# A change to a kernel

A Trainium2 kernel in raw Bass. Each change is traced through the code before it is run; then its result is given, and at the end why.

## The inputs

From the reference program:

~~~python
kernel_name = 'mk_metaformer_d2_conv_nchw384_r4_8709e0'
~~~

The reference program's inputs, by name, type and shape:

~~~text
x: float32 [4, 96, 56, 56]
L0_conv_w_v: float32 [96, 1, 3, 3]
L0_conv_b_v: float32 [96]
L0_conv_w_q: float32 [96, 1, 3, 3]
L0_conv_b_q: float32 [96]
L0_conv_w_k: float32 [96, 1, 3, 3]
L0_conv_b_k: float32 [96]
L0_conv_w_off1: float32 [96, 1, 3, 3]
L0_conv_b_off1: float32 [96]
L0_conv_ln_g: float32 [96]
L0_conv_ln_b: float32 [96]
L0_conv_w_off2: float32 [2, 96]
L0_conv_w_out: float32 [96, 96]
L0_ffn_gate_w: float32 [96, 4]
L0_ffn_gate_b: float32 [4]
L0_ffn_w1: float32 [4, 96, 384]
L0_ffn_b1: float32 [4, 384]
L0_ffn_w2: float32 [4, 384, 96]
L0_ffn_b2: float32 [4, 96]
L1_conv_w77: float32 [96, 1, 7, 7]
L1_conv_b77: float32 [96]
L1_conv_w53: float32 [96, 1, 5, 3]
L1_conv_b53: float32 [96]
L1_conv_w35: float32 [96, 1, 3, 5]
L1_conv_b35: float32 [96]
L1_conv_w7w: float32 [96, 1, 1, 7]
L1_conv_w7h: float32 [96, 1, 7, 1]
L1_conv_w5w: float32 [96, 1, 1, 5]
L1_conv_w5h: float32 [96, 1, 5, 1]
L1_ffn_gate_w: float32 [96, 4]
L1_ffn_gate_b: float32 [4]
L1_ffn_w1: float32 [4, 96, 384]
L1_ffn_b1: float32 [4, 384]
L1_ffn_w2: float32 [4, 384, 96]
L1_ffn_b2: float32 [4, 96]
~~~

## The kernel

This version passes the check below. Parts that the changes do not touch are left out, as marked.

~~~python
import math
from collections import namedtuple
from contextlib import ExitStack
import concourse.bass as bass
from concourse import mybir
F32 = mybir.dt.float32
F32R = mybir.dt.float32r
I32 = mybir.dt.int32
U32 = mybir.dt.uint32
ALU = mybir.AluOpType
ACT = mybir.ActivationFunctionType
AX_X = mybir.AxisListType.X
NB, C, SIDE = 4, 96, 56
PIX = SIDE * SIDE
KSIDE = SIDE // 2
POINTS = KSIDE * KSIDE
E, HID = 4, 384
SCALE = 32 ** -0.5
SUB = 2 * SIDE
NSUB = 4
TILE = NSUB * SUB
TILES = PIX // TILE
SUBS = TILES * NSUB
CHUNKS = E * HID // 128
CPE = HID // 128
G = 3
Q = 4
QPIX = PIX // Q
QROWS = SIDE // Q
QPTS = POINTS // Q
HPTS = QPTS // 2
GQ = 2 * Q
VBLK = QPIX // SUB
YCOL = QPIX // 2
PAD_A, PAD_C = 1, 3
ROWS_A = QROWS + 2 * PAD_A
CG = 6
CGROUPS = C // CG
BAND = QROWS + 2 * PAD_C
BANDS = Q
BANDPIX = QROWS * SIDE
K_IN, K_OUT = CG * BAND, CG * QROWS
XCOLS = BANDS * SIDE
T_OWN, T_PIX, T_ATT = 4, 5, 7
FILLS = CGROUPS // 2
FILL_STEP, FILL_CHUNK, FILL_PITCH, FILL_MM = 4, 2, 7, 3
LN_C_EPS, LN_T_EPS, TOPK_EPS = 1e-6, 1e-5, 1e-9
LN_EPS = {"c": LN_C_EPS, "f": LN_T_EPS}
PARTS = 4
HID_RING, H_BANKS, Y_BANKS = 4, 2, 2
XRING = 8
CEN = 3
SPLIT_SLOTS = (4, 5, 6, 7)
LAG = {4: 3, 5: 3, 6: 3, 7: 3}
DEPTH = {4: 3, 5: 4, 6: 4, 7: 4}
FFN = [(0, 0), (0, 1), (0, 2), (1, 0), (0, 3), (1, 1), (1, 2), (1, 3)]
# ... lines 57 to 63 stand in the diff
              (-1, 3): [("a0", 6), ("a1", 0)], (-1, 4): [("a1", 1), ("a1", 2)], (-1, 5): [("a1", 3)],
# ... lines 65 to 71 stand in the diff
LEAD_ADD = {(11, "combine1"): (0, 1), (11, "combine2"): (2,), (11, "combine3"): (3,), (12, "normalize0"): (4,),
            (12, "combine1"): (5,), (12, "combine2"): (6,), (12, "combine3"): (7,)}
ON_PE = {0: ("off", "query", "key", "query"), 1: ("off", "key")}
TAPS_OF = {"value": 0, "key": 1, "off": 2, "query": 3}
STEPS = [(-1, p) for p in range(LEAD)] + [(slot, p) for slot in range(SLOTS) for p in range(TILES)]
Job = namedtuple("Job", "n place kind image tile norm step")
JOBS, PLACED = {}, []
for _slot, _p in STEPS:
    if _slot < 0 or (_slot, _p) in START_JOBS:
        _todo = [what and (what[0][0], int(what[0][1]), what[1]) for what in START_JOBS.get((_slot, _p), [])]
    elif _p <= 2:
        _todo = [(*NORM_SLOT[_slot], 2 * _p + i) for i in (1, 2)] if _slot in NORM_SLOT else []
    elif _p <= 5:
        _todo = [("f", _slot + 1, 2 * _p - 6 + i) for i in (0, 1)] if _slot + 1 < SLOTS else []
    else:
        _todo = [("f", _slot + 1, 6)] if _slot + 1 < SLOTS else []
        _todo += [(*NORM_SLOT[_slot + 1], 0)] if _slot + 1 in NORM_SLOT else []
    JOBS[_slot, _p] = []
    for _place, (_kind, _image, _tile) in [(i, what) for i, what in enumerate(_todo) if what]:
        _job = Job(len(PLACED), _place, "f" if _kind == "f" else "c", _image, _tile,
                   None if _kind == "f" else (_kind, _image), (_slot, _p))
        PLACED.append(_job)
        JOBS[_slot, _p].append(_job)
DEEP = 5
EARLY = [(0, 1), (1, 2), (2, 4), (4, 7), (7, 10)]
EARLY_JOBS = EARLY[-1][1]
LATE, LATE_FIRST = {}, {}
for _i, _step in enumerate(STEPS):
    LATE_FIRST[_step] = [job for job in JOBS[STEPS[_i - 1]] if job.place == 0 and 0 < _i <= DEEP]
    LATE[_step] = [job for job in JOBS[STEPS[_i - 1]] if job.place == 1] if _i > 0 else []
DIRECT = (0, 3)
GATE_TILES = ((0, 4), (4, TILES))
GATE_STEP = {(-1, LEAD - 2): (0, 0), (0, 0): (0, 1),
             **{(slot, TILES - 2 + part): (slot + 1, part) for slot in range(SLOTS - 1) for part in range(2)}}
GATE_TURN = {after: GATE_STEP[step] for step, after in zip(STEPS, STEPS[1:]) if step in GATE_STEP and after != (0, 0)}
GATE_TURN[-1, LEAD - 1] = 0, 0
def deep(job):
    return job.step[0] < 0 and job.step[1] < DEEP
def ffn_slot(slot):
    return slot if slot >= 0 else None
def attn_stages(slot, p):
# ... lines 113 to 125 stand in the diff
        if 0 <= i < FILLS * FILL_PITCH:
            return b, i // FILL_PITCH, i % FILL_PITCH
    return None, None, None
def metaformer_kernel(nc, a, out):
    with ExitStack() as ctx:
        def sb(name, shape, dt=F32):
            return ctx.enter_context(nc.sbuf_tensor(name, shape, dt))
        def bank(name):
            return ctx.enter_context(nc.psum_tensor(name, [128, 512], F32))
        def sem(name):
            return ctx.enter_context(nc.semaphore(name))
        def scratch(name, shape):
            return nc.dram_tensor(name, shape, F32, kind="Internal").ap()
        norm = {"a": scratch("norm_a", (NB, C, (SIDE + 2 * PAD_A) * SIDE)),
                "c": scratch("norm_c", (NB, SIDE + 2 * PAD_C, C, SIDE))}
        pad = {"a": PAD_A, "c": PAD_C}
        x_in = a["x"].rearrange("b c h w -> b c (h w)")
        x_attn = scratch("x_attn", (NB + 1, C, PIX))[1:NB + 1]
        x_ffn0 = scratch("x_ffn0", (NB + 1, C, PIX))[1:NB + 1]
        x_conv = scratch("x_conv", (NB + 1, C, PIX))[1:NB + 1]
        x_out = out.rearrange("b c h w -> b c (h w)")
        value_pairs = [scratch(f"value_pairs{b}", (PIX + 1, 2, C)) for b in range(NB)]
        wc_dram = scratch("wc_dram", (C, 49))
        bc_dram = scratch("bc_dram", (C,))
        gates_dram = scratch("gates_dram", (SLOTS + 1, E * PIX))[1:SLOTS + 1]
        ln_src = {"a": x_in, "c": x_ffn0}
        ffn_src = [(x_attn, x_conv)[l][b] for l, b in FFN]
        ffn_dst = [(x_ffn0, x_out)[l][b] for l, b in FFN]
        ident = sb("ident", [128, 128])
        q_mask = sb("q_mask", [128, Q])
        ref_pos = sb("ref_pos", [HPTS, 2 * GQ])
        minus_half = sb("minus_half", [128, GQ])
        w1h0_at = nc.sbuf_base
        w1h0_mem = sb("w1h0", [128, E * HID], F32R)
        w1h = [w1h0_mem[0:C, :], sb("w1h1", [C, E * HID], F32R)]
        w1l = [sb(f"w1l{l}", [C, E * HID], F32R) for l in range(2)]
        w2_0_at = nc.sbuf_base
        w2_0 = sb("w2_0", [128, CHUNKS, C])
        kv = sb("kv", [128, G, 128])
        ln_gb = sb("ln_gb", [HPTS, 2, C])
        w_off2 = sb("w_off2", [HPTS, 2, C])
        w_out = sb("w_out", [C, C])
        to_quarters = sb("to_quarters", [32, 128])
        zeros = sb("zeros", [128, PAD_C * SIDE])
        w2 = [w2_0, sb("w2_1", [128, CHUNKS, C])]
# ... lines 171 to 178 left out
        CONV_W = sum(math.prod(shape) for shape in conv_w.values())
        all_w = sb("all_w", [128, CONV_W])
        def views(tile):
            at, parts = 0, []
            for shape in conv_w.values():
                n = math.prod(shape)
                names = "xyz"[:len(shape)]
                parts.append(tile[:, at:at + n].rearrange(
# ... lines 187 to 191 left out
        pick = sb("pick", [CG * 7, K_IN + CG * (QROWS - 1)])
        taps_cd = sb("taps_cd", [CG * 7, CGROUPS * 7])
        group_of = sb("group_of", [K_IN, CG])
# ... lines 195 to 206 left out
        hidden.append(sb("hidden3", [128, TILE]))
# ... lines 208 to 216 left out
        parts = [slice(first * NSUB, last * NSUB) for first, last in GATE_TILES]
        subs = [some.stop - some.start for some in parts]
# ... lines 219 to 262 left out
        for mem, g0, n in ((toep_own, 0, T_OWN), (pix_mem, T_OWN, T_PIX), (kon_mem, T_OWN + T_PIX, T_ATT)):
            toep_parts.append((g0, n, mem[0:K_IN, 0:n * 7 * K_OUT].rearrange("p (t c r) -> p t c r", c=CG, r=QROWS)))
# ... lines 265 to 347 left out
        xq_direct = sem("xq_direct")
        a_step = sem("a_step")
        pool_diag_set = sem("pool_diag_set")
        diag_set = sem("diag_set")
        cv_full = sem("cv_full")
        cv_free = sem("cv_free")
        at_full = sem("at_full")
        at_free = sem("at_free")
        o_step = sem("o_step")
        o_var = sem("o_var")
        o_scale = sem("o_scale")
        o_gelu = sem("o_gelu")
        o_tanh = sem("o_tanh")
        o_index = sem("o_index")
        values_st = sem("values_st")
        gathered = [sem(f"gathered{r}") for r in range(2)]
        val_done = sem("val_done")
        xres_ld = sem("xres_ld")
        attn_st = [sem(f"attn_st{q}") for q in range(Q)]
        acc_ld = [sem(f"acc_ld{i}") for i in range(PARTS)]
        xt_ld = sem("xt_ld")
        conv_st = [sem(f"conv_st{b}") for b in range(NB)]
        A_PARTS = [("value",), ("value", "query")] + [("value", "off", "key", "query")] * (NB - 2)
        A_AT, A_END = [], []
        for parts_on_dve in A_PARTS:
            at = A_END[-1] if A_END else 0
            A_AT.append({name: at + G * 9 * i for i, name in enumerate(parts_on_dve)})
            A_END.append(at + G * 9 * len(parts_on_dve))
        CV_AT = {}
        for b, names in ON_PE.items():
            for i, name in enumerate(names):
                CV_AT.setdefault((b, name), []).append(sum(G * len(ON_PE[image]) for image in range(b)) + G * i)
        CV_END = [sum(G * len(ON_PE[image]) for image in range(b + 1)) for b in ON_PE]
        OFF_RUNS = 7
        AT_USES = 2 + VBLK + 2 + 1 + G + 2 * Q
        AT_KEY, AT_KV, AT_M2, AT_Y = 2 + VBLK, 4 + VBLK, 5 + VBLK, 5 + VBLK + G
        AT_OFF = [0 if b in ON_PE else VBLK for b in range(NB)]
        AT_VAL = [2 if b in ON_PE else 0 for b in range(NB)]
        GEN_RO = 4
        GEN = -(-QROWS // GEN_RO)
        GEN_STEP = {(1, 3): 0, (3, 3): 1}
        at_order = [("attn", 0), ("attn", 1), ("attn", 2), ("gen", 0), ("conv", 0), ("attn", 3), ("gen", 1),
                    ("conv", 1), ("conv", 2), ("conv", 3)]
        at_size = {"attn": AT_USES, "gen": GEN, "conv": FILLS}
        AT = {user: sum(at_size[kind] for kind, _ in at_order[:i]) for i, user in enumerate(at_order)}
# ... lines 393 to 399 stand in the diff
        LEAD_APPLY, LEAD_BACK, LEAD_MOVE, LEAD_SCORES, LEAD_LATE_MOVE = (3, 8), 8, 9, 10, 2
        OFF_TAKE = {(0, 0, 2): (0,), (0, 0, 5): (1,), (0, 0, 6): (2,), (1, 1, 2): (0, 1, 2)}
        QUERY_CONV = {(0, 9): (0, 0), (0, 10): (0, 1), (2, 10): (0, 2), (3, 3): (1, 0), (3, 8): (1, 1), (4, 2): (1, 2)}
        QUERY_TAKE = {(0, 11): (0, 0), (1, 2): (0, 1), (2, 11): (0, 2), (3, 8): (1, 0), (3, 11): (1, 1), (4, 5): (1, 2)}
        KEY_CONV = {(0, 2, 11): 0, (0, 3, 0): 1, (0, 3, 1): 2, (1, 1, 4): 0, (1, 1, 5): 1, (1, 1, 7): 2}
        KEY_TAKE = {(0, 3, 0): 0, (0, 3, 1): 1, (0, 3, 3): 2, (1, 1, 5): 0, (1, 1, 6): 1, (1, 1, 8): 2}
        DIAG_AT = {(4, 11): ("query", 0), (5, 1): ("query", 1), (5, 4): ("query", 2), (5, 8): ("key", 0),
                   (5, 9): ("key", 1), (5, 10): ("key", 2)}
        DIAG_POOL = {3: ((0, 7), (7, 9), (9, 14)), 4: ((14, 18), (18, 21), (21, 24), (24, 27))}
        BACK_DEEP, MOVE_DEEP, APPLY_DEEP = 8, (3, 8), (4, 9)
        const_count = [0]
        BAND_TILES = [3, 4, 6, 7]
        QUARTER_TILES = [2, 4, 6, 7]
        XQ_LOADS = [sum(Q + (image in DIRECT) for image in range(b + 1)) for b in range(NB)]
        LAST_ROW = PIX // TILE * TILE // SIDE - (Q - 1) * QROWS - TILE // SIDE + PAD_A
        CONV_STORE, ACC_LOAD = {}, {}
        for b in range(NB):
            for piece in range(PARTS):
                at = FILL_STEP * CHUNKS + FILL_CHUNK + FILL_PITCH * (FILLS // PARTS * (piece + 1) - 1) + 5
                ahead, p = divmod(at // CHUNKS, TILES)
                CONV_STORE[CONV_SLOT[b] + ahead, p] = b, piece
                ACC_LOAD[CONV_SLOT[b], 3 + piece] = b, piece
        def norm_stores(norm, parity, tiles=TILES):
            return 16 * sum(job.norm == norm and not direct(job) and job.n % 2 == parity and job.tile < tiles for job in PLACED)
        first_f = next(job.n for job in PLACED if job.kind == "f")
        def turn_bank(n):
            return lg_ps if n < first_f and n % 2 else lt_ps
        def same_bank(n):
            return max([m for m in range(n) if turn_bank(m) is turn_bank(n)], default=-1)
        def direct(job):
            return job.norm is not None and job.norm[0] == "a" and job.norm[1] in DIRECT and job.tile == TILES - 1
        def from_attn(job):
            return job.kind == "f" and job.image == 0
        def loads(n):
            return 16 * sum(job.n % 2 == n % 2 and not from_attn(job) for job in PLACED[EARLY_JOBS:n + 1])
        def f_count(job):
            return TILES * job.image + job.tile
        def tile_before(slot, p):
            u, m = (slot, p - 1) if p > 0 else (slot - 1, TILES - 1)
            return (u, m) if u in SPLIT_SLOTS else None
        def gate_chunk(slot, p):
            return 7 if p == 0 and tile_before(slot, p) else 2
        def lo_count(k, c):
            return CHUNKS * (k - TILES * SPLIT_SLOTS[0]) + c + 1
        def ring(tau):
# ... lines 445 to 460 left out
        def _(sp):
# ... lines 462 to 495 left out
            def load_early(i):
                first, last = EARLY[i]
                cut = min(last, TILES)
                if first < cut:
                    sp.dma_start(vq_mem[0:C, first * TILE:cut * TILE], x_in[0][:, first * TILE:cut * TILE])\
                        .then_inc(early_ld[i], 16)
                else:
                    sp.dma_start(vq_mem[0:C, first * TILE:last * TILE], x_in[1][:, (first - TILES) * TILE:(last - TILES) * TILE])\
                        .then_inc(early_ld[i], 16)
            def load_norm(n):
# ... lines 506 to 515 left out
                else:
# ... lines 517 to 522 left out
                    else:
                        sp.wait_ge(conv_st[b], 16 * CG * PARTS)
# ... lines 525 to 541 left out
            def load_quarter(b, q):
                if b == 0:
                    sp.wait_ge(pads_done["a"], 16 * 2)
                else:
                    sp.wait_ge(a_step, A_END[b - 1])
                    sp.wait_ge(cv_full, CV_END[min(b, len(ON_PE)) - 1])
                if b == 3:
                    sp.wait_ge(at_free, AT["conv", 0] + FILLS)
                split = b in DIRECT and q == Q - 1
                for i in range(2):
                    sp.wait_ge(norm_st["a", b, i], norm_stores(("a", b), i, TILES - 1 if split else QUARTER_TILES[q]))
                for r0, r1 in ((0, LAST_ROW), (ROWS_A - PAD_A, ROWS_A)) if split else ((0, ROWS_A),):
                    sp.dma_start(xq[q::Q, :, r0 * SIDE:r1 * SIDE], norm["a"][b].rearrange("(g c) n -> c g n", g=G)[
                        :, :, q * QPIX + r0 * SIDE:q * QPIX + r1 * SIDE]).then_inc(xq_ld, 16)
            def load_band(b, r):
# ... lines 557 to 564 left out
                sp.dma_start(x_mem[0:K_IN, r * CGROUPS * SIDE:(r + 1) * CGROUPS * SIDE],
                             norm["c"][b].rearrange("y (c g) x -> (y c) (g x)", c=CG)[
                                 r * QROWS * CG:(r * QROWS + BAND) * CG]).then_inc(xt_ld, 16)
# ... lines 568 to 582 left out
            def band_rows(img, i):
                return img.rearrange("(c g) (r o x) -> c o (g r) x", c=CG, r=BANDS, x=SIDE)[i]
            def acc_rows(b, i):
                return acc[b % 2][i * QROWS:(i + 1) * QROWS].rearrange("p g (r x) -> p (g r) x", x=SIDE)
            def part_rows(part):
                return slice(part * CGROUPS // PARTS * BANDS, (part + 1) * CGROUPS // PARTS * BANDS)
            def load_acc(b, part):
                if part == 0:
# ... lines 591 to 596 left out
                    if b >= 2:
                        sp.wait_ge(conv_st[b - 2], 16 * CG * PARTS)
                for i in range(CG):
                    sp.dma_start(acc_rows(b, i)[:, part_rows(part)], band_rows(x_ffn0[b], i)[:, part_rows(part)])\
                        .then_inc(acc_ld[part], 16)
            def store_conv(b, part):
                sp.wait_ge(at_free, AT["conv", b] + FILLS // PARTS * (part + 1))
                for i in range(CG):
                    sp.dma_start(band_rows(x_conv[b], i)[:, part_rows(part)], acc_rows(b, i)[:, part_rows(part)])\
                        .then_inc(conv_st[b], 16)
            def load_taps():
                sp.wait_ge(wc_done, 1)
                with nc.allow_non_contiguous_dma("small"):
                    sp.dma_start(wc_dram.rearrange("(g c) n -> c g n", g=G), w_c[0::Q]).then_inc(wc_st, 16)
                    sp.dma_start(bc_dram.rearrange("(g c) -> c g", g=G), b_c[0::Q, 0]).then_inc(wc_st, 16)
                    sp.wait_ge(wc_st, 32)
                    for i in range(7):
                        sp.dma_start(taps_cd[CG * i:CG * i + CG, :].rearrange("p (g x) -> p g x", g=CGROUPS),
                                     wc_dram.rearrange("(c g) (y x) -> y c g x", c=CG, y=7)[i]).then_inc(toep_ld, 16)
                    for i in range(CG):
                        sp.dma_start(bias_c[i * QROWS:(i + 1) * QROWS, :],
                                     bc_dram.rearrange("(c g) -> c g", c=CG)[i:i + 1].broadcast_to([QROWS, CGROUPS]))\
                            .then_inc(toep_ld, 16)
                    sp.wait_ge(pool_set, 6)
                    at = CG * (QROWS - 1)
                    sp.dma_start(pick[:, at:at + CG * 7], a["c_ident"][0:CG * 7, 0:CG * 7]).then_inc(pick_ld, 16)
            def store_values(b, j):
                sp.wait_ge(at_free, AT["attn", b] + AT_VAL[b] + j + 1)
                for side in range(2):
                    sp.dma_start(value_pairs[b][1 - side:PIX + 1 - side, side].rearrange(
                        "(q j p) c -> j p q c", q=Q, p=SUB)[j], v_tok[:, :, j, :]).then_inc(values_st, 16)
            def store_attn(b, q):
                sp.wait_ge(at_free, AT["attn", b] + AT_Y + 2 * (q + 1))
                cols = slice(q * QPIX, (q + 1) * QPIX)
                sp.dma_start(x_attn[b][:, cols], x_res[:, cols]).then_inc(attn_st[q], 16)
            for i in range(len(EARLY)):
                load_early(i)
            load_tap_rows()
            sp.dma_start(w_out[:, :], a["L0_conv_w_out"]).then_inc(w_out_ld, 16)
            sp.dma_start(q_mask[:, :], a["c_q_mask"]).then_inc(w_out_ld, 16)
            zero_pads("a")
            load_norm(EARLY_JOBS)
            for (slot, p), after in zip(STEPS, STEPS[1:] + [None]):
                u = ffn_slot(slot)
                stages = {stage: b for b, stage in attn_stages(slot, p)}
                jobs = {job.place: job for job in JOBS[slot, p]}
                coming = {job.place: job for job in JOBS.get(after, [])}
                conv = CONV_SLOT.index(slot) if slot in CONV_SLOT else None
                lagging = tile_before(slot, p) if u is not None else None
                if u is not None and p == 0:
                    load_gates(u, 0, 0)
                    if lagging is None:
                        load_gates(u, 0, 1)
                        load_res(u, 0)
                if 6 in stages:
                    store_attn(stages[6], 0)
                if 0 in coming and coming[0].n != EARLY_JOBS:
                    load_norm(coming[0].n)
                if slot < 0 and p == 3:
                    load_quarter(0, 0)
                    load_quarter(0, 1)
                if 0 in stages and slot >= 0:
                    for q in range(2):
                        load_quarter(stages[0], q)
                for job in LATE[slot, p]:
                    store_norm(job)
                if slot < 0 and p == 3:
                    load_quarter(0, 2)
                    load_quarter(0, 3)
                if 0 in stages and slot >= 0:
                    load_quarter(stages[0], 2)
                    load_quarter(stages[0], 3)
                if p == 2 and conv is not None:
                    load_band(conv, 0)
                    load_band(conv, 1)
                if p == 3 and conv is not None:
                    load_band(conv, 3)
                if any(stage == (5 if b in ON_PE else 4) for stage, b in stages.items()):
                    b = stages[5 if 5 in stages and stages[5] in ON_PE else 4]
                    for q in range(Q):
                        if b > 0:
                            sp.wait_ge(attn_st[q], 16 * b)
                    if b == 1:
                        for job in PLACED:
                            if from_attn(job):
                                sp.wait_ge(ln_turned, job.n + 1)
                    if b == 0:
                        sp.wait_ge(cv_full, CV_END[0])
                    sp.dma_start(x_res[:, :], x_in[b]).then_inc(xres_ld, 16)
                if lagging:
                    load_gates(u, p, 1)
                    store_ffn(*lagging)
                    load_res(u, p)
                if u is not None and p < TILES - 1:
                    load_gates(u, p + 1, 0)
                if 6 in stages:
                    store_attn(stages[6], 1)
                if slot < 0 and 1 in coming and coming[1].n != EARLY_JOBS:
                    load_norm(coming[1].n)
                if 2 in stages:
                    for j in range(3):
                        store_values(stages[2], j)
                if 0 in jobs:
                    store_norm(jobs[0])
                if p == 2 and conv is not None:
                    load_band(conv, 2)
                if 6 in stages:
                    store_attn(stages[6], 2)
                if slot >= 0 and 1 in coming:
                    load_norm(coming[1].n)
                if 2 in stages:
                    for j in range(3, VBLK):
                        store_values(stages[2], j)
                if 6 in stages:
                    store_attn(stages[6], 3)
                if (slot, p) == (-1, 4):
                    load_constants()
                if (slot, p) == (-1, 4):
# ... lines 715 to 723 left out
                if (slot, p) == (-1, 9):
                    for q in range(Q):
                        load_quarter(1, q)
# ... lines 727 to 744 left out
        def _(act):
# ... lines 746 to 833 left out
            def attention(b, stage, c):
                if stage == 2 and TURNS <= c < TURNS + VBLK:
                    take_value(b, c - TURNS)
                if b in ON_PE:
                    for g in OFF_TAKE.get((b, stage, c), ()):
# ... lines 839 to 862 left out
            for slot, p in STEPS:
                u = ffn_slot(slot)
                stages = attn_stages(slot, p)
                for c in range(CHUNKS):
# ... lines 867 to 885 left out
                    for job in LATE[slot, p]:
                        if c == LATE_APPLY and job.step[0] >= 0:
# ... lines 888 to 908 left out
        def _(pool):
# ... lines 910 to 923 left out
            def make_diags(first, last):
                blocks = off_runs[first, last]
                shape = [128, last - first, 128]
                taps = w_a[:, TAPS_OF["off"]].rearrange("p g t -> p (g t)")[:, first:last]
                pool.tensor_tensor(blocks[:, 0:128 * (last - first)].rearrange("p (t n) -> p t n", n=128),
                                   ident[:, :].unsqueeze(1).broadcast_to(shape), taps.unsqueeze(2).broadcast_to(shape),
# ... lines 930 to 938 left out
            def gather(b, first, last):
# ... lines 940 to 942 left out
                for i in range(first, last):
# ... lines 944 to 948 left out
            for slot, p in STEPS:
# ... lines 950 to 952 left out
                chain_stage = 2 if stages.get(2) in ON_PE else 3
# ... lines 954 to 975 left out
                if slot < 0 and p in DIAG_POOL:
# ... lines 977 to 979 left out
                    for first, last in DIAG_POOL[p]:
                        make_diags(first, last)
# ... lines 982 to 992 left out
        def _(pe):
# ... lines 994 to 1002 left out
            def turn_in(job):
# ... lines 1004 to 1008 left out
                elif n < EARLY_JOBS:
                    src = vq_mem[0:C, tile_cols(n)]
                    pe.wait_ge(early_ld[[first <= n < last for first, last in EARLY].index(True)], 16)
# ... lines 1012 to 1062 left out
            def first(k, l, c):
# ... lines 1064 to 1109 left out
            def times_query(b, i):
                if i == 0:
                    if "query" in ON_PE.get(b, ()):
# ... lines 1113 to 1174 left out
            def make_toeplitz(n, i):
                pe.wait_ge(at_free, AT["gen", n] + i)
                if n == 0 and i == 0:
                    pe.wait_ge(pick_ld, 16)
                    pe.wait_ge(toep_ld, 16 * (7 + CG))
                rows = range(i * GEN_RO, min(QROWS, (i + 1) * GEN_RO))
                for j, ro in enumerate(rows):
                    last = pe.matmul(at_ps[0:K_IN, j * CGROUPS * 7:(j + 1) * CGROUPS * 7],
                                     pick[:, CG * (QROWS - 1 - ro):CG * (QROWS - 1 - ro) + K_IN], taps_cd[:, :],
# ... lines 1184 to 1199 left out
            for slot, p in STEPS:
# ... lines 1201 to 1207 left out
                for c in range(CHUNKS):
                    if u is not None:
                        first(TILES * u + p, FFN[u][0], c)
# ... lines 1211 to 1218 left out
                    for job in JOBS[slot, p]:
                        if c == (LATE_TURN.get((slot, p), TURN_IN[1]) if job.place else TURN_IN[0]):
# ... lines 1221 to 1236 left out
                    if u is not None:
                        at = CHUNKS * (TILES * u + p) + c
                        while seconds <= at - LAG.get(u, 1):
# ... lines 1240 to 1252 left out
        def _(dve):
# ... lines 1254 to 1287 left out
            def fold_taps():
# ... lines 1289 to 1308 left out
                dve.tensor_reduce(group_of[:, :], ident[0:K_IN, 0:K_IN].rearrange("p (r c) -> p c r", c=CG),
# ... lines 1310 to 1338 left out
                dve.wait_ge(hid_used, HID_RING + CHUNKS * k + CPE * (e + 1))
                dve.wait_ge(gate_ld[e // 2], 16 * (k + 1))
                if e == 0:
                    dve.wait_ge(summed, 3 * k)
                dve.scalar_tensor_tensor(part[:, e, :], y_ps[e % Y_BANKS][0:C, 0:TILE], b2[l][:, e:e + 1],
                                         gate_t[e // 2][0:C, e % 2, :], ALU.add, ALU.mult).then_inc(y_used, 1)
            def sum_pairs(u, m):
                k = TILES * u + m
                dve.wait_ge(y_used, Y_BANKS + E * (k + 1))
                dve.tensor_tensor(pair[0:C, :, :], part[:, 0:2, :], part[:, 2:4, :], ALU.add).then_inc(summed, 1)
            def sum_experts(u, m):
                k = TILES * u + m
                dve.wait_ge(summed, 3 * k + 1)
                dve.tensor_tensor(part[:, 0, :], pair[0:C, 0, :], pair[0:C, 1, :], ALU.add).then_inc(summed, 1)
            def sum_residual(u, m):
                k = TILES * u + m
                dve.wait_ge(summed, 3 * k + 2)
                dve.wait_ge(res_ld, 16 * (k + 1))
                if m > 0:
                    dve.wait_ge(ffn_st[u], 16 * m)
                elif u > 0:
                    dve.wait_ge(ffn_st[u - 1], 16 * TILES)
                dve.tensor_tensor(ffn_out[:, :], part[:, 0, :], res[:, :], ALU.add).then_inc(summed, 1)
            def taps3(out_ap, in_ap, n, g, at, step, stride):
                side = SIDE // stride
                rows_in = in_ap.rearrange("p (r x) -> p r x", x=SIDE)
                rows_out = out_ap.rearrange("p (r x) -> p r x", x=side)
                order = [(0, 1)] + [(dy, dx) for dy in range(3) for dx in range(3) if (dy, dx) != (0, 1)]
                done = []
                for i, (dy, dx) in enumerate(order):
                    x0 = 1 if dx == 0 else 0
                    x1 = side - 1 if dx == 2 and stride == 1 else side
                    c0 = stride * x0 + dx - 1
                    nr = QROWS // stride
                    src = rows_in[:, dy:dy + stride * (nr - 1) + 1:stride, c0:c0 + stride * (x1 - x0 - 1) + 1:stride]
                    dst = rows_out[:, :, x0:x1]
                    w = w_a[:, n, g, dy * 3 + dx:dy * 3 + dx + 1]
                    def op(i=i, src=src, dst=dst, w=w):
                        if i == 0:
                            ins = dve.tensor_scalar(dst, src, w, b_a[:, n, g:g + 1], ALU.mult, ALU.add)
                        else:
                            dve.wait_ge(a_step, at + step * (i - 1) + 1)
                            ins = dve.scalar_tensor_tensor(dst, src, w, dst, ALU.mult, ALU.add)
                        ins.then_inc(a_step, 1)
                    done.append(op)
# ... lines 1384 to 1390 stand in the diff
                        0 if stage == 0 else 6:6 if stage == 0 else 9] for g in range(2)]
                if stage == 1:
                    more = taps3(value[:, 2, :], srcs[2], 0, 2, at["value"] + 18, 1, 1)
                if stage == 2 and "off" in at:
                    lists = [taps3(off[:, g, :], srcs[g], 2, g, at["off"] + g, 3, 2) for g in range(G)]
                if stage == 3 and "key" in at:
                    lists = [taps3(key[:, g, :], srcs[g], 1, g, at["key"] + g, 3, 2) for g in range(G)]
                if stage > 3 and "query" in at:
                    lists = [taps3(query[:, g, :], srcs[g], 3, g, at["query"] + g, 3, 1)[q0:q1] for g in range(G)]
                return [op for some in zip(*lists) for op in some] + more
            def spread_taps(n, i):
                dve.wait_ge(at_full, AT["gen", n] + i + 1)
                rows = min(QROWS - i * GEN_RO, GEN_RO)
                for g0, groups, part_t in toep_parts[n:]:
                    src = at_ps[0:K_IN, 0:rows * CGROUPS * 7].rearrange("p (r t) -> p t r", r=rows)[
                        :, g0 * 7:(g0 + groups) * 7]
                    shape = [K_IN, groups * 7, CG, rows]
                    ins = dve.tensor_tensor(part_t[:, :, :, i * GEN_RO:i * GEN_RO + rows],
                                            src.unsqueeze(2).broadcast_to(shape),
                                            group_of[:, :].unsqueeze(1).unsqueeze(3).broadcast_to(shape), ALU.mult)
                ins.then_inc(at_free, 1)
            def add_fill(b, f):
                dve.wait_ge(at_full, AT["conv", b] + f + 1)
                if f % (FILLS // PARTS) == 0:
                    dve.wait_ge(acc_ld[f // (FILLS // PARTS)], 16 * CG * (b + 1))
                for g in (2 * f, 2 * f + 1):
                    ins = dve.scalar_tensor_tensor(acc[b % 2][:, g, :], at_ps[0:K_OUT, g % 2 * XCOLS:(g % 2 + 1) * XCOLS],
                                                   bias_c[:, g:g + 1], acc[b % 2][:, g, :], ALU.add, ALU.add)
                ins.then_inc(at_free, 1)
            def chain(b, n0):
                n = [n0]
                def link(ins, wait=True):
                    ins.then_inc(o_step, 1)
                    n[0] += 1
                    if wait:
                        dve.wait_ge(o_step, O_STEPS * b + n[0])
                return link
            def add_y(b, i):
                if i == 0:
                    dve.wait_ge(xres_ld, 16 * (b + 1))
                dve.wait_ge(at_full, AT["attn", b] + AT_Y + i + 1)
                cols = slice(i * YCOL, (i + 1) * YCOL)
                dve.tensor_tensor(x_res[:, cols], at_bank(b, AT_Y + i)[0:C, 0:YCOL], x_res[:, cols], ALU.add).then_inc(at_free, 1)
            def norm_off(b):
                base = AT["attn", b]
# ... lines 1436 to 1562 left out
            ORDER_LEAD = ("normalize0", "combine0", "combine1", "normalize1", "split_late", "combine2", "split0", "scores",
                          "combine3", "gates", "sum", "sum_experts", "sum_residual", "end")
            READY = dict(normalize0=2.4, combine0=3.95, split_late=4.2, combine1=6.95, normalize1=7.8, combine2=9.95,
                         split0=10.0, scores=10.6, combine3=12.95, gates=13, sum=13, sum_experts=13, sum_residual=13,
                         end=14)
            TAPS_BEFORE = dict(normalize0=3, combine0=3, split_late=0, combine1=9, normalize1=6, combine2=1, split0=0,
                               scores=1, combine3=8, gates=0, sum=1, sum_experts=0, sum_residual=0, end=4)
            SPLIT_READY = {}
            for lag in sorted(set(LAG.values())):
                ready = dict(normalize0=2.4, split_late=4.2, normalize1=7.8, split0=10.0, scores=10.65, gates0=9.3,
                             gates0_end=10.7, gates1=13.3, gates1_end=15.3, end=11.99)
                ready.update({f"lo{c}": c + 1.6 for c in range(CHUNKS)})
                ready.update({f"combine{e}": CPE * (e + 1) + lag - 0.05 for e in range(E)})
                ready.update(sum=12.2 + lag, sum_experts=13.2 + lag, sum_residual=14.2 + lag)
                SPLIT_READY[lag] = ready
            def split_order(slot, p):
                names = []
                if slot in SPLIT_SLOTS:
                    names += [(at, name, (slot, p)) for name, at in SPLIT_READY[LAG[slot]].items() if at < CHUNKS]
                if tile_before(slot, p):
                    of = tile_before(slot, p)
                    names += [(at - CHUNKS, name, of) for name, at in SPLIT_READY[LAG[of[0]]].items() if at >= CHUNKS]
                return sorted(names)
            none = dict.fromkeys(ORDER, 0)
            TAPS_SLOT = {0: dict(none, combine2=8, combine3=9, end=7), 6: dict(none, normalize0=1),
                       2: dict(none, normalize0=3, combine0=3, combine1=9, normalize1=6)}
            TAPS_LEAD = {0: dict(none, combine2=1, end=1), 1: dict(none, combine0=5, combine1=3, combine2=4, end=3)}
            BESIDE = {(2, "end"): norm_off, (3, "combine0"): apply_off, (3, "combine1"): offsets,
                      (3, "combine3"): positions}
            BESIDE_LEAD = {(2, "normalize0"): norm_off, (2, "combine1"): apply_off, (2, "scores"): offsets,
                           (2, "combine3"): positions}
            Y_BEFORE = {"normalize1": (0,), "combine2": (1, 2), "combine3": (3, 4, 5, 6), "end": (7,)}
            def fills_before(slot, p, name):
                ready = [(READY[m], m) for m in ORDER]
                if slot in SPLIT_SLOTS:
                    ready = [(at, m) for at, m, of in split_order(slot, p)] + [(CHUNKS, "end")]
                for f in range(FILLS):
                    for b, first in enumerate(CONV_SLOT):
                        done = ((first - slot) * TILES + FILL_STEP - p) * CHUNKS + FILL_CHUNK + FILL_PITCH * f + 4.9
                        names = [m for at, m in ready if at >= done]
                        if 0 <= done < CHUNKS and names[0] == name:
                            add_fill(b, f)
            for slot, p in STEPS:
                u = ffn_slot(slot)
                stages = attn_stages(slot, p)
# ... lines 1608 to 1618 stand in the diff
                if 0 in jobs or 6 in by_stage:
                    here.add("normalize0")
                if 1 in jobs:
# ... lines 1622 to 1628 stand in the diff
                if slot in SPLIT_SLOTS:
                    order = [name for _, name, _ in split_order(slot, p)]
                    owner = {name: of for _, name, of in split_order(slot, p)}
                share = [before.get(name, 0) if name in here else 0 for name in order]
                at = 0
# ... lines 1634 to 1639 stand in the diff
                        powers = [job.n for job in jobs.values() if i > order.index(f"normalize{job.place}")]
                        if powers:
                            dve.wait_ge(ln_scale, max(powers) + 1)
                    for op in ops[at:till]:
                        op()
                    at = till
                    for b, stage in stages:
                        beside = BESIDE_LEAD if b in ON_PE else BESIDE
                        if (stage, name) in beside:
                            beside[stage, name](b)
                        if stage == 5 and name == "combine1":
                            sample_row(b, 0)
                        if stage == 5 and name == "combine3":
                            sample_row(b, 1)
                    if slot < 0:
                        for y in LEAD_ADD.get((p, name), ()):
                            add_y(0, y)
                    if (slot, p, name) == (-1, 11, "combine0"):
                        split_weights(0)
                    if 6 in by_stage and slot >= 0:
                        for y in Y_BEFORE.get(name, ()):
                            add_y(by_stage[6], y)
                    fills_before(slot, p, name)
                    if (slot, p) in GEN_STEP and name in ("split_late", "combine1", "normalize1", "combine2"):
                        spread_taps(GEN_STEP[slot, p], ("split_late", "combine1", "normalize1", "combine2").index(name))
                    if name == "normalize0" and 0 in jobs:
                        normalize(jobs[0])
                    if name == "normalize1" and 1 in jobs:
                        normalize(jobs[1])
                    if name == "split_late":
                        for job in late:
                            split_tile(job)
                    if name == "split0" and 0 in jobs and jobs[0].kind == "f":
                        split_tile(jobs[0])
                    if (slot, p, name) == (-1, LEAD - 2, "end"):
                        read_scores(0, 0)
                    if (slot, p, name) == (-1, LEAD - 1, "combine0"):
                        rank_gates(0, 0)
                        pick_gates(0, 0)
                    if owner[name] in GATE_STEP:
                        gates = GATE_STEP[owner[name]]
                        if name == ("normalize1", "scores")[gates[1]]:
                            read_scores(*gates)
                        if name == ("combine2", "gates")[gates[1]] and slot not in SPLIT_SLOTS:
                            rank_gates(*gates)
# ... lines 1685 to 1726 left out
def kernel(**inputs):
# ... lines 1728 to 1732 left out
    for name, value in {**inputs, **_constants()}.items():
# ... lines 1734 to 1740 left out
~~~

## The check

Each version is built for the chip and then run in the instruction-level simulator with its race detector on. The run must end, and the outputs must be finite and agree with the reference within bounds. A version can fail by a data race, a semaphore race, a deadlock, NaN or inf, wrong values, a read of memory that it has not written, or a refusal by the build. The simulator fills memory that was never written with NaN and refuses most reads of bytes that still belong to an earlier tile.

## Change 1, to the kernel above

~~~diff
--- before.py
+++ after.py
@@ -57,7 +57,7 @@
 SLOTS = len(FFN)
 SLOT = {image: u for u, image in enumerate(FFN)}
 NORM_SLOT = {1: ("c", 0), 2: ("a", 3), 3: ("c", 1), 4: ("c", 2), 5: ("c", 3)}
-ATTN_SLOT = {2: 0, 3: 2}
+ATTN_START = {2: (0, 2), 3: (2, 2)}
 CONV_SLOT = [1, 3, 4, 5]
 LEAD = 15
 START_JOBS = {(-1, 0): [("a0", 0), ("a0", 1)], (-1, 1): [("a0", 2), ("a0", 3)], (-1, 2): [("a0", 4), ("a0", 5)],
@@ -65,7 +65,10 @@
               (-1, 7): [None, ("a1", 4)], (-1, 8): [("a1", 5), ("a1", 6)], (-1, 9): [("a2", 0), ("a2", 1)],
               (-1, 10): [None, ("a2", 2)], (-1, 11): [("a2", 3), ("f0", 0)], (-1, 12): [("f0", 1), ("f0", 2)],
               (-1, 13): [("f0", 3), ("f0", 4)], (-1, 14): [("f0", 5), ("f0", 6)], (0, 0): [("a2", 4), ("a2", 5)],
-              (0, 1): [("a2", 6)], (0, 2): []}
+              (0, 1): [("a2", 6), ("a3", 0)], (0, 2): [("a3", 1), ("a3", 2)],
+              (1, 6): [("f2", 6), ("a3", 3)], (2, 0): [("a3", 4), ("a3", 5)], (2, 1): [("c1", 0), ("a3", 6)],
+              (2, 2): [("c1", 1), ("c1", 2)], (2, 6): [("f3", 6), ("c1", 3)], (3, 0): [("c1", 4), ("c1", 5)],
+              (3, 1): [("c1", 6)], (3, 2): []}
 START_ATTN = {5: [(0, 0)], 6: [(0, 1)], 7: [(0, 2)], 8: [(0, 3)], 9: [(0, 4)], 10: [(0, 5)], 11: [(0, 6)],
               12: [(1, 0)], 13: [(1, 1)], 14: [(1, 2)]}
 LEAD_Y = {(11, 5): 0, (11, 6): 1, (11, 7): 2, (11, 9): 3, (12, 0): 4, (12, 3): 5, (12, 7): 6, (12, 9): 7}
@@ -113,13 +116,14 @@
     if slot < 0:
         return START_ATTN.get(p, [])
     if slot == 0 and p < 3:
-        return [(1, p + 4)]
-    for b, first in ATTN_SLOT.items():
-        if slot == first and p >= 3:
-            return [(b, p - 3)]
-        if slot == first + 1 and p < 3:
-            return [(b, p + 4)]
-    return []
+        stages = [(1, p + 4)]
+    else:
+        stages = []
+    for b, (first, step) in ATTN_START.items():
+        stage = (slot - first) * TILES + p - step
+        if 0 <= stage < TILES:
+            stages.append((b, stage))
+    return stages
 def conv_chunk(slot, p, c):
     for b, first in enumerate(CONV_SLOT):
         i = ((slot - first) * TILES + p - FILL_STEP) * CHUNKS + c - FILL_CHUNK
@@ -393,7 +397,7 @@
         O_STEPS, G_STEPS, VAL_STEPS = 19, 12, 6
         TURNS, KEY_TURNS = 3, 5
         KV_CHUNK, M2_CHUNK, Y_CHUNK = 2, 3, 6
-        Q_ROUNDS = {4: (0, 5), 5: (5, 8), 6: (8, 9)}
+        Q_ROUNDS = ({4: (0, 5), 5: (5, 8), 6: (8, 9)}, {4: (0, 5), 5: (5, 9)})
         TURN_IN, LATE_TURN = (1, 6), {(-1, 11): 8}
         APPLY, BACK, MOVE, SCORES = 6, 7, 8, 9
         LATE_APPLY, LATE_BACK, LATE_MOVE, LATE_SCORES = 1, 2, 3, 5
@@ -1384,7 +1388,7 @@
                 return done
             def attn_taps(b, stage):
                 srcs = [xq[:, g, 0:ROWS_A * SIDE] for g in range(G)]
-                q0, q1 = Q_ROUNDS.get(stage, (0, 0))
+                q0, q1 = Q_ROUNDS[b == 1].get(stage, (0, 0))
                 lists, more, at = [], [], A_AT[b]
                 if stage < 2:
                     lists = [taps3(value[:, g, :], srcs[g], 0, g, at["value"] + g, 2, 1)[
@@ -1608,11 +1612,10 @@
                 jobs = {job.place: job for job in JOBS[slot, p]}
                 late = [job for job in LATE[slot, p] if job.kind == "f"]
                 by_stage = {stage: b for b, stage in stages}
-                ops = [op for b, stage in stages for op in attn_taps(b, stage)]
+                taps = {stage: attn_taps(b, stage) for b, stage in stages}
+                ops = [op for some in taps.values() for op in some]
                 if (slot, p) == (-1, 5):
                     dve.wait_ge(taps_set, 1)
-                if by_stage.get(0) == 3:
-                    dve.wait_ge(conv_st[0], 16 * CG * PARTS)
                 here = {"end"} if slot >= 0 else set(ORDER)
                 if u is not None:
                     here |= {"combine0", "combine1", "combine2", "combine3", "sum", "sum_experts", "sum_residual"}
@@ -1622,7 +1625,7 @@
                     here.add("normalize1")
                 before = TAPS_BEFORE
                 for stage in by_stage:
-                    if ops and stage in (TAPS_SLOT if slot >= 0 else TAPS_LEAD):
+                    if taps[stage] and stage in (TAPS_SLOT if slot >= 0 else TAPS_LEAD):
                         before = (TAPS_SLOT if slot >= 0 else TAPS_LEAD)[stage]
                 order = ORDER if slot >= 0 else ORDER_LEAD
                 owner = dict.fromkeys(order, (u, p))
@@ -1634,6 +1637,8 @@
                 for i, name in enumerate(order):
                     till = len(ops) * sum(share[:i + 1]) // sum(share)
                     if at == 0 and till > 0 and 0 in by_stage:
+                        if by_stage[0] == 3:
+                            dve.wait_ge(conv_st[0], 16 * CG * PARTS)
                         dve.wait_ge(xq_ld, 16 * XQ_LOADS[by_stage[0]])
                         dve.wait_ge(xq_direct, 16 * G * sum(image <= by_stage[0] for image in DIRECT))
                     if slot < 0 and till > at:
~~~

### Trace

1. The hunks in order.
 - `ATTN_SLOT` becomes `ATTN_START = {2: (0, 2), 3: (2, 2)}`.
 - `START_JOBS` changes its entries for (0,1) and (0,2) and gains explicit ones for (1,6), (2,0), (2,1), (2,2), (2,6), (3,0), (3,1), (3,2), which move the `a3` and `c1` norm tiles.
 - `attn_stages` may now return two images for one step.
 - `Q_ROUNDS` becomes a pair. Image 1 finishes its query taps in stage 5.
 - `attn_taps` indexes it with `b == 1`.
 - The DVE loop builds `taps` per stage, and its `conv_st[0]` wait moves down to the first tap.
 - The choice of `before` now tests `taps[stage]`.
 - Semaphores touched through these: `a_step`, `xq_ld`, `conv_st`, `norm_st`, `at_free`. Buffers: `xq`, `query`, `x_res`.

2. Stage table.
 - For (0,0) and (0,1), `stages = [(1, 4)]` and `[(1, 5)]`. Image 2 gives stage p-2, which is negative.
 - For (0,2), `stages` begins as `[(1, 6)]`, and image 2 gives 0*7+2-2 = 0, so the result is `[(1, 6), (2, 0)]`.
 - For (0,3) to (0,6), image 2 runs stages 1 to 4. At (1,0) and (1,1) it runs 5 and 6.
 - Image 3 runs 0 to 4 at (2,2) to (2,6), then 5 and 6 at (3,0) and (3,1).
 - Only (0,2) carries two images. The stage numbers differ, so the dicts keyed by stage lose nothing.

3. Jobs.
 - `a3` tiles are 0 at (0,1), 1 and 2 at (0,2), 3 at (1,6), 4 and 5 at (2,0), 6 at (2,1). That is seven, each once.
 - `c1` tiles are 0 at (2,1), 1 and 2 at (2,2), 3 at (2,6), 4 and 5 at (3,0), 6 at (3,1). That is seven, each once.
 - `f2` tile 6 and `f3` tile 6 are kept in the overrides of (1,6) and (2,6).
 - `c1` reads `x_ffn0` of image 1, produced in slot 1, before slot 2. The guard inside `load_norm` is partly left out.
 - Tile 6 of `a3` is place 1 at (2,1). It is stored through `LATE` at (2,2), which precedes the loads of quarters 2 and 3 there. Quarters 0 and 1 need tiles below 4 only, which (1,6) has supplied with its late store at (2,0). This closes.

4. Does image 2's load overwrite `xq` while image 1 still reads it?
 - `load_quarter(2, q)` waits `a_step >= A_END[1]` and `cv_full >= CV_END[1]`.
 - A_END[0] = 27 and A_END[1] = 27+54 = 81. Image 1's query has 27 operations, at rounds (0,5) and (5,9), so all are issued by the end of (0,1).
 - `Q_ROUNDS[True].get(6, (0, 0))` then gives an empty slice at stage 6. The counts agree and the reuse is guarded.

5. The tiles of `a2` for those loads.
 - Tiles 4 and 5 are jobs of (0,0); tile 5 is stored late at (0,1). Tile 6 is place 0 of (0,1) and is stored there.
 - All `norm_st["a", 2, i]` stores are therefore ahead of (0,2) on the SP queue. No wait there depends on a later SP line.

6. Image 3's moved wait `conv_st[0] >= 16*CG*PARTS`.
 - The last piece of `CONV_STORE` has at = 48+2+7*7+5 = 104. `divmod(104 // 12, 7)` = (1, 1), so its key is slot 1+1 = 2, p = 1.
 - The first tap of image 3 is at (2,2), and the wait still precedes the write to its value buffer. Lines 727 to 744 are left out, but the key precedes the wait's step. Nothing suspicious remains here.

7. Now the one step with two images. SP at (0,2), with `stages = {6: 1, 2's stage 0: 2}`, meets in printed order:
 - `if 6 in stages: store_attn(stages[6], 0)`
 - `load_norm(coming[0].n)`
 - `load_quarter(stages[0], q)` for q = 0, 1
 - the late stores
 - `load_quarter(stages[0], 2)` and `load_quarter(stages[0], 3)`
 `store_attn(1, 0)` begins with `sp.wait_ge(at_free, AT["attn", 1] + AT_Y + 2)`. VBLK = 784/112 = 7, AT_Y = 5+7+3 = 15 and AT_USES = 2+7+2+1+3+8 = 23. AT["attn", 1] = 23, so the wait is for 23+15+2 = 40. The 15 earlier uses of image 1 bring the count to 38, so 40 needs both `add_y(1, 0)` and `add_y(1, 1)`.

8. Where does DVE issue those at (0,2)?
 - `Y_BEFORE = {"normalize1": (0,), "combine2": (1, 2), ...}`, and they are issued under `if 6 in by_stage and slot >= 0`, after the tap operations of the same name.
 - `taps[6]` is empty and `taps[0]` is not, so `before` becomes `TAPS_SLOT[0] = dict(none, combine2=8, combine3=9, end=7)`.
 - `u` is 0, so `combine2` is in `here`, and slot 0 is not a split slot. `ORDER` itself is left out.
 - Every name other than these three has share 0. With the usual combine order the first nonzero `till` comes at `combine2`: len(ops)*8//24 > 0.
 - There `at == 0 and till > 0 and 0 in by_stage` holds. DVE executes `dve.wait_ge(xq_ld, 16 * XQ_LOADS[2])`, then the taps, and only then `add_y(1, 1)`.
 - Were `combine3` or `end` to stand earlier, the wait would come earlier still.

9. Can `xq_ld` reach its target without SP passing `store_attn(1, 0)`?
 - XQ_LOADS[2] = 5+4+4 = 13, so the target is 208. Images 0 and 1 supply 5 and 4 loads, which makes 144.
 - The missing 64 come from the four `load_quarter(2, q)`, issued only under `0 in stages`, after the blocked `store_attn`.

10. Can `at_free` reach 40 by another route?
 - The semaphore counts uses of the attention bank in `at_order`. Image 2's uses follow image 1's eight y uses, and "gen" and "conv" come later still.
 - The 40th increment is that of `add_y(1, 1)`, which sits behind the blocked DVE wait. Act or PE has no printed line that adds to this count for image 1's y results.
 - Before the change the last stage of image 1 and stage 0 of image 2 lay in different steps, (0,2) and (0,3). DVE then finished every y before the `xq_ld` wait.

11. Weighing.
 - SP waits for `at_free` 40, which needs DVE past `combine2`'s tap wait. DVE waits for `xq_ld` 208, which needs SP past `store_attn(1, 0)`.
 - Both queues issue in program order, and a wait stops what follows it, so the cycle closes on every schedule. The norm tiles, the `xq` reuse and the moved `conv_st` wait showed no fault ahead of it. The forecast is a deadlock at step (0,2).

Verdict before the run: it deadlocks (chance of passing: 4 in 100).

### Result

The version deadlocked.

~~~text
DeadlockException: Deadlock detected!
simulate(): machine quiescent with 42 timeline(s) still parked — deadlock:
  core 0 I-15180: parked on SemWait { wait: SyncWait { sync_type: semaphore, id: 196, ant_name: Some("xq_ld"), wait_mode: sem_ge_imm, wait_value: Some(208), wait_reg: None }, receive_overhead_ns: 11 }
  core 0 I-2061: parked on SemWait { wait: SyncWait { sync_type: semaphore, id: 159, ant_name: Some("h_full"), wait_mode: sem_ge_imm, wait_value: Some(34), wait_reg: None }, receive_overhead_ns: 4 }
  core 0 I-299: parked on SemWait { wait: SyncWait { sync_type: semaphore, id: 204, ant_name: Some("at_free"), wait_mode: sem_ge_imm, wait_value: Some(40), wait_reg: None }, receive_overhead_ns: 0 }
  core 0 I-5269: parked on SemWait { wait: SyncWait { sync_type: semaphore, id: 134, ant_name: Some("ln_var"), wait_mode: sem_ge_imm, wait_value: Some(32), wait_reg: None }, receive_overhead_ns: 8 }
  core 0 I-7382: parked on SemWait { wait: SyncWait { sync_type: semaphore, id: 204, ant_name: Some("at_free"), wait_mode: sem_ge_imm, wait_value: Some(40), wait_reg: None }, receive_overhead_ns: 29 }
[cut]
~~~

## Trying a fix

Steps 7 to 9 found it: at (0, 2) DVE is parked on `xq_ld` 208, and SP on `at_free` 40 in `store_attn(1, 0)`. All four quarter loads must precede that store, because `load_norm` for the next f1 tile likely needs the stored image.

~~~diff
--- before.py
+++ after.py
@@ -654,4 +654,7 @@
                         load_res(u, 0)
                 if 6 in stages:
+                    if 0 in stages:
+                        for q in range(Q):
+                            load_quarter(stages[0], q)
                     store_attn(stages[6], 0)
                 if 0 in coming and coming[0].n != EARLY_JOBS:
@@ -660,5 +663,5 @@
                     load_quarter(0, 0)
                     load_quarter(0, 1)
-                if 0 in stages and slot >= 0:
+                if 0 in stages and 6 not in stages and slot >= 0:
                     for q in range(2):
                         load_quarter(stages[0], q)
@@ -668,5 +671,5 @@
                     load_quarter(0, 2)
                     load_quarter(0, 3)
-                if 0 in stages and slot >= 0:
+                if 0 in stages and 6 not in stages and slot >= 0:
                     load_quarter(stages[0], 2)
                     load_quarter(stages[0], 3)
~~~

The hoisted loads wait for `a_step` 81, the finished convolutions and the a2 stores, all issued by the end of (0, 1), so `xq_ld` reaches 208 without any y result. DVE then adds the y tiles and SP stores them. Each quarter is still loaded once, and other steps keep their order. The risk is a hidden second fault: left-out buffer aliases or per-engine code that mishandles two images at (0, 2), or the moved norm tiles. Chance of passing: 76 in 100.

The patched version passed the check.

The pass confirms that the cycle is gone and that the quarter loads' own waits are met at that point; it tests the three edits together. The patched version was not run on a chip. The patch cures the fault, keeps the step that two images share, and gives up issuing `load_norm` ahead of these loads and the late stores ahead of those of quarters 2 and 3. Issuing `add_y(1, 1)` before the tap wait on DVE is another place, not tried. The need of `load_norm` for the stored image was a guess at left-out lines, and it is not why the loads must precede the store: with DVE unchanged they must, because DVE issues `add_y(1, 1)` only after `xq_ld` 208. The guess bears only on whether the store could instead be moved down past `load_norm`.

## Why change 1 failed

The rule comes from the code: a wait holds back everything later in its own queue, and here each of the two waits needed work that stood behind the other. Before the change, image 1's last stage and image 2's first lay in different steps, so DVE issued every `add_y` of image 1 before its `xq_ld` wait. A chip would hang too: the Trainium skill's hang-debugging page lists unsatisfiable semaphore waits as a cause (not run).

The trace in hindsight. The forecast was right, and steps 7 to 9 decided it.

Step 8 assumed "the usual combine order" because `ORDER` is left out; the parked wait of `xq_ld` supports it. Step 10's claim about other increments of `at_free` leans partly on left-out lines, and the deadlock agrees with it. Steps 3 and 6 rest partly on left-out lines of `load_norm` and of SP. The deadlock came before image 3's quarter loads and did not test them; the patched version ran past them and passed.

To carry over. When a schedule change moves work of several queues, for instance by letting two images' stages share one step, list each queue's waits and work in issue order and check that they close no cycle. A wait may stand ahead of work that another queue needs, as long as what it waits for does not itself stand behind that other queue's wait, directly or through the waits of further queues.
